# Retuned software pipeline of the adaLN/SSM/MoE kernel: three-deep decay buffer with an SBUF slot, single gate-row buffer, generic PSUM rings, finer FFN step slices and new schedule weights

A Trainium2 kernel in raw Bass, reviewed for correctness before it was run.

## The reference

~~~python
import numpy as np
import jax
import jax.numpy as jnp
def _softmax(x, axis=-1):
    return jax.nn.softmax(x, axis=axis)
def _gelu(x):
    return jax.nn.gelu(x, approximate=True)
def _silu(x):
    return jax.nn.silu(x)
def _sigmoid(x):
    return jax.nn.sigmoid(x)
def _layernorm(x, axis=-1, eps=1e-05):
    m = jnp.mean(x, axis=axis, keepdims=True)
    v = jnp.var(x, axis=axis, keepdims=True)
    return (x - m) / jnp.sqrt(v + eps)
def _scatter_add(tgt, idx, src, axis=0):
    return tgt.at[idx].add(src)
def _segment_sum(src, seg, n):
    return jax.ops.segment_sum(src, seg, n)
kernel_name = 'mk_adaln_d1_jaxref_r4_805883'
def setup_inputs(seed: int=0):
    np.random.seed(seed)
    _w = jnp.asarray
    def _L0_attn_setup():
        import jax, jax.numpy as jnp
        from jax import lax
        import numpy as np
        D_MODEL, D_STATE, D_CONV, DT_RANK = (512, 16, 4, 128)
        B, L = (2, 256)
        key = jax.random.key(seed)
        ks = jax.random.split(key, 6)
        return {'x': jax.random.normal(ks[0], (B, L, D_MODEL), dtype=jnp.float32), 'conv_w': jax.random.normal(ks[1], (D_MODEL, 1, D_CONV), dtype=jnp.float32) * 0.2, 'conv_b': jnp.zeros((D_MODEL,), dtype=jnp.float32), 'xproj_w': jax.random.normal(ks[2], (DT_RANK + 2 * D_STATE, D_MODEL), dtype=jnp.float32) * 0.02, 'dtproj_w': jax.random.normal(ks[3], (D_MODEL, DT_RANK), dtype=jnp.float32) * 0.05, 'dtproj_b': jnp.zeros((D_MODEL,), dtype=jnp.float32), 'A_log': jnp.zeros((D_MODEL, D_STATE), dtype=jnp.float32), 'D_skip': jnp.ones((D_MODEL,), dtype=jnp.float32)}
    _L0_attn_in = _L0_attn_setup()
    def _L0_ffn_setup():
        import jax, jax.numpy as jnp
        import numpy as np
        D = 512
        H_TOTAL = 2048
        E = 8
        K = 2
        HE = H_TOTAL // E
        B, S = (2, 512)
        key = jax.random.key(seed)
        ks = jax.random.split(key, 8)
        scale_up = 1.0 / np.sqrt(D)
        scale_dn = 1.0 / np.sqrt(HE)
        return {'x': jax.random.normal(ks[0], (B, S, D), dtype=jnp.float32), 'Wg1': jax.random.normal(ks[1], (E, D), dtype=jnp.float32) * 0.02, 'Wg2': jax.random.normal(ks[2], (E, E), dtype=jnp.float32) * 0.2, 'Wup': jax.random.uniform(ks[3], (E, HE, D), dtype=jnp.float32, minval=-scale_up, maxval=scale_up), 'bup': jax.random.uniform(ks[4], (E, HE), dtype=jnp.float32, minval=-scale_up, maxval=scale_up), 'Wdown': jax.random.uniform(ks[5], (E, D, HE), dtype=jnp.float32, minval=-scale_dn, maxval=scale_dn), 'bdown': jax.random.uniform(ks[6], (E, D), dtype=jnp.float32, minval=-scale_dn, maxval=scale_dn)}
    _L0_ffn_in = _L0_ffn_setup()
    _L0_c = _w((lambda *s: np.random.randn(*s).astype(np.float32) * 0.05)(4, 512))
    _L0_wmod = _w((lambda *s: np.random.randn(*s).astype(np.float32) * 0.05)(512, 6 * 512) * 512 ** (-0.5))
    _d = {'L0_attn_x': _L0_attn_in['x'], 'L0_attn_conv_w': _L0_attn_in['conv_w'], 'L0_attn_conv_b': _L0_attn_in['conv_b'], 'L0_attn_xproj_w': _L0_attn_in['xproj_w'], 'L0_attn_dtproj_w': _L0_attn_in['dtproj_w'], 'L0_attn_dtproj_b': _L0_attn_in['dtproj_b'], 'L0_attn_A_log': _L0_attn_in['A_log'], 'L0_attn_D_skip': _L0_attn_in['D_skip'], 'L0_ffn_Wg1': _L0_ffn_in['Wg1'], 'L0_ffn_Wg2': _L0_ffn_in['Wg2'], 'L0_ffn_Wup': _L0_ffn_in['Wup'], 'L0_ffn_bup': _L0_ffn_in['bup'], 'L0_ffn_Wdown': _L0_ffn_in['Wdown'], 'L0_ffn_bdown': _L0_ffn_in['bdown'], 'L0_c': _L0_c, 'L0_wmod': _L0_wmod}
    _x0 = _d['L0_attn_x']
    _d['L0_attn_x'] = jax.random.normal(jax.random.fold_in(jax.random.key(seed), 1), (4, 1024, 512), dtype=_x0.dtype)
    del _x0
    return _d
def reference(L0_attn_x, L0_attn_conv_w, L0_attn_conv_b, L0_attn_xproj_w, L0_attn_dtproj_w, L0_attn_dtproj_b, L0_attn_A_log, L0_attn_D_skip, L0_ffn_Wg1, L0_ffn_Wg2, L0_ffn_Wup, L0_ffn_bup, L0_ffn_Wdown, L0_ffn_bdown, L0_c, L0_wmod):
    def _L0_attn_ref(x, conv_w, conv_b, xproj_w, dtproj_w, dtproj_b, A_log, D_skip):
        import jax, jax.numpy as jnp
        from jax import lax
        import numpy as np
        D_MODEL, D_STATE, D_CONV, DT_RANK = (512, 16, 4, 128)
        B, L = (2, 256)
        b, l, d = x.shape
        k = conv_w.shape[-1]
        n = A_log.shape[-1]
        r = dtproj_w.shape[-1]
        xt = jnp.transpose(x, (0, 2, 1))
        xp = jnp.pad(xt, ((0, 0), (0, 0), (k - 1, 0)))
        u = lax.conv_general_dilated(xp, conv_w, window_strides=(1,), padding='VALID', feature_group_count=d) + conv_b[None, :, None]
        u_bld = jnp.transpose(u, (0, 2, 1))
        x_dbl = jnp.einsum('bld,ed->ble', u_bld, xproj_w)
        dt = x_dbl[..., :r]
        Bm = x_dbl[..., r:r + n]
        Cm = x_dbl[..., r + n:]
        delta = jax.nn.softplus(jnp.einsum('blr,dr->bld', dt, dtproj_w) + dtproj_b)
        A = -jnp.exp(A_log)
        deltaA = jnp.exp(delta[..., None] * A)
        deltaBu = delta[..., None] * Bm[:, :, None, :] * u_bld[..., None]
        def step(h, inp):
            dA, dBu, c = inp
            h = dA * h + dBu
            y = jnp.einsum('bdn,bn->bd', h, c)
            return (h, y)
        h0 = jnp.zeros((b, d, n), dtype=x.dtype)
        _, ys = lax.scan(step, h0, (jnp.transpose(deltaA, (1, 0, 2, 3)), jnp.transpose(deltaBu, (1, 0, 2, 3)), jnp.transpose(Cm, (1, 0, 2))))
        y = jnp.transpose(ys, (1, 0, 2)) + u_bld * D_skip
        return y
    def _L0_ffn_ref(x, Wg1, Wg2, Wup, bup, Wdown, bdown):
        import jax, jax.numpy as jnp
        import numpy as np
        D = 512
        H_TOTAL = 2048
        E = 8
        K = 2
        HE = H_TOTAL // E
        B, S = (2, 512)
        Bd, Sd, Dd = x.shape
        T = Bd * Sd
        xt = x.reshape(T, Dd)
        logits = jnp.tanh(xt @ Wg1.T) @ Wg2.T
        _, top_idx = jax.lax.top_k(logits, K)
        top_logits = jnp.take_along_axis(logits, top_idx, axis=1)
        top_scores = jax.nn.softmax(top_logits.astype(jnp.float32), axis=1).astype(logits.dtype)
        rows = jnp.arange(T)[:, None]
        scores = jnp.zeros_like(logits).at[rows, top_idx].set(top_scores)
        up = jnp.einsum('td,ehd->teh', xt, Wup) + bup
        h = jax.nn.silu(up)
        down = jnp.einsum('teh,eoh->teo', h, Wdown) + bdown
        out = jnp.einsum('te,teo->to', scores, down)
        return out.reshape(Bd, Sd, Dd)
    x = L0_attn_x
    mod = (_silu(L0_c) @ L0_wmod).reshape(L0_c.shape[0], 6, 1, -1)
    sa, ca, ga, sb, cb, gb = (mod[:, 0], mod[:, 1], mod[:, 2], mod[:, 3], mod[:, 4], mod[:, 5])
    ga = (2 * (ga >= 0) - 1) * jnp.maximum(jnp.abs(ga), 0.25)
    gb = (2 * (gb >= 0) - 1) * jnp.maximum(jnp.abs(gb), 0.25)
    h = _layernorm(x, axis=-1) * (1 + ca) + sa
    x = x + ga * _L0_attn_ref(h, L0_attn_conv_w, L0_attn_conv_b, L0_attn_xproj_w, L0_attn_dtproj_w, L0_attn_dtproj_b, L0_attn_A_log, L0_attn_D_skip)
    h = _layernorm(x, axis=-1) * (1 + cb) + sb
    x = x + gb * _L0_ffn_ref(h, L0_ffn_Wg1, L0_ffn_Wg2, L0_ffn_Wup, L0_ffn_bup, L0_ffn_Wdown, L0_ffn_bdown)
    return x
_drawn_inputs = setup_inputs
def setup_inputs(seed=0):
    import zlib
    import numpy as np
    out = dict(_drawn_inputs(seed))
    spreads = {'L0_attn_conv_b': (0.0, 0.294),
     'L0_attn_dtproj_b': (0.0, 0.8),
     'L0_attn_A_log': (0.0, 0.8),
     'L0_attn_D_skip': (1.0, 0.6)}
    factors = {'L0_attn_xproj_w': 4.319,
     'L0_attn_dtproj_w': 8.0,
     'L0_ffn_bup': 64.0,
     'L0_ffn_bdown': 8.0,
     'L0_ffn_Wup': 3.995,
     'L0_ffn_Wdown': 3.672}
    for name, (base, spread) in spreads.items():
        noise = np.random.default_rng([zlib.crc32(name.encode()), seed]).standard_normal(out[name].shape)
        drawn = base * np.exp(spread * noise) if base else spread * noise
        out[name] = jnp.asarray(drawn.astype(out[name].dtype))
    for name, factor in factors.items():
        out[name] = (out[name] * factor).astype(out[name].dtype)
    return out
~~~

## The kernel before

This version passed the check below.

Parts that the change does not touch are left out, as marked.

~~~python
import concourse.bass as bass
from concourse import mybir
from contextlib import ExitStack
T, D, NS, NC = 4096, 512, 16, 8
CT, FT = 512, 256
NE, NM = 8, 16
AHEAD, A_END, LAG, DEFER = 2, 0.95, 3, 8
WS = 1.7
EARLY, GAP, LOAD = 14, 2, 2
def adaln_kernel(nc, x, pvec, alog, ct, wmod, xpT, dtT, wg1T, wg2T, wupT, bup, wdT, bdn, out):
    f32, f32r, u32 = mybir.dt.float32, mybir.dt.float32r, mybir.dt.uint32
    ALU, ACT = mybir.AluOpType, mybir.ActivationFunctionType
    EPS = 1e-5
    ctx = ExitStack()
    with ctx:
        def sb(name, shape, dt=f32):
            return ctx.enter_context(nc.sbuf_tensor(name, shape, dt))
        ACC = sb("ACC", [128, 10, D])
        U = sb("U", [128, 4, CT])
        DELP = sb("DELP", [128, 2, 4, CT + 3])
        DEL = DELP[:, :, :, 3:CT + 3]
        DU = sb("DU", [128, 2, 4, CT])
        BR = sb("BR", [128, 2, CT])
        DB = sb("DB", [128, 3, CT])
        H = sb("H", [128, 2, 4, CT])
        G = sb("G", [128, 4, FT])
        TY = sb("TY", [128, 4 * FT])
        XH = sb("XH", [128, 4 * FT])
        TG = sb("TG", [NE, FT])
        TO = sb("TO", [128, D])
        TH = TY[:, 0:2 * FT].rearrange("p (s t) -> p s t", s=2)
        YS = TY[:, 2 * FT:4 * FT].rearrange("p (s t) -> p s t", s=2)
        SR = sb("SR", [128, 2, FT])
        H2H = sb("H2H", [128, 4, FT], f32r)
        H2L = sb("H2L", [128, 4, FT], f32r)
        WUH = sb("WUH", [128, 4, 2048], f32r)
        WUL = sb("WUL", [128, 4, 2048], f32r)
        WD = sb("WD", [128, NM, D])
        GB = sb("GB", [128, 2, D])
        XP = sb("XP", [128, 4, 160])
        DTP = sb("DTP", [128, D])
        PV = sb("PV", [128, 4, 7])
        BUP = sb("BUP", [128, NM])
        BUPH = sb("BUPH", [128, NM])
        AN = sb("AN", [128, 4, NS])
        CTX = sb("CTX", [128, 4, 4])
        SC = sb("SC", [128, 4, 4])
        MOD = sb("MOD", [128, 5, 4, 4])
        MT1 = sb("MT1", [128, 16])
        MT2 = sb("MT2", [128, 16])
        DGA = sb("DGA", [128, 4, 4])
        WG1 = sb("WG1", [128, 4, NE])
        WG2 = sb("WG2", [NE, NE])
        BDN = sb("BDN", [NE, D])
        ID = sb("ID", [128, 128])
        ONE = sb("ONE", [128, 1])
        MH = sb("MH", [128, 4])
        IO = sb("IO", [128, NE])
        CTM = sb("CTM", [128, 2, 4, NS])
        ST = sb("ST", [128, NS, 4])
        HC = sb("HC", [128, 4, 3])
        NA = [sb(f"NA{i}", [128, 4, k]) for i, k in enumerate((6, 2, 1, 1))]
        NF = [sb(f"NF{i}", [128, 2, k]) for i, k in enumerate((6, 2, 1, 1))]
        LG = sb("LG", [128, 2, NE])
        MX = sb("MX", [128, 2, NE])
        IX = sb("IX", [128, 2, NE], u32)
        IXF = sb("IXF", [128, 2, NE])
        DM = sb("DM", [128, 2])
        PE1 = sb("PE1", [128, 2])
        P1 = sb("P1", [128, 2])
        P2 = sb("P2", [128, 2])
        S1 = sb("S1", [128, 2, NE])
        S2 = sb("S2", [128, 2, NE])
        STT = sb("STT", [NE, 2, FT])
        banks = [ctx.enter_context(nc.psum_tensor(f"pb{i}", [128, 512], f32)) for i in range(8)]
        DA, HT, UP, DN = banks[0:2], banks[2:4], banks[4:6], banks[6:8]
        bscr = nc.dram_tensor("bscr", [NC, NS, CT], f32).ap()
        sscr = nc.dram_tensor("sscr", [2 * NC, NE, FT], f32).ap()
        gscr = nc.dram_tensor("gscr", [4, D], f32).ap()
        sems = {e: ctx.enter_context(nc.semaphore(f"s_{e}")) for e in ("pe", "act", "dve", "pool")}
        queue = {e: [] for e in ("pe", "act", "dve", "pool", "sp")}
        count = {}
        tick = {}
        def after(e, names):
            for name in names:
                s, v = tick[name]
                queue[e].append(lambda eng, s=s, v=v: eng.wait_ge(s, v))
        def op(e, name, fn, *names):
            after(e, names)
            count[e] = count.get(e, 0) + 1
            tick[name] = (sems[e], count[e])
            queue[e].append(lambda eng: fn(eng).then_inc(sems[e], 1))
        def dma(sem, name, dst, src, *names):
            after("sp", names)
            if sem not in sems:
                sems[sem] = ctx.enter_context(nc.semaphore(f"s_{sem}"))
            count[sem] = count.get(sem, 0) + 16
            tick[name] = (sems[sem], count[sem])
            queue["sp"].append(lambda eng: eng.dma_start(dst, src).then_inc(sems[sem], 16))
        held = {"h": [None, None], "u": [None, None]}
        turn = {"h": 1, "u": 1}
        def take(ring="u"):
            i = 1 - turn[ring]
            if held[ring][i] == "open":
                i = 1 - i
            turn[ring] = i
            last = held[ring][i]
            held[ring][i] = "open"
            assert last != "open"
            return (ring, i), (HT if ring == "h" else UP)[i], () if last is None else last
        def give(i, *names):
            held[i[0]][i[1]] = names
        def mm(bank, name, pairs, *names, each=()):
            after("pe", names)
            n = len(pairs)
            for k, (l, r) in enumerate(pairs):
                after("pe", each[k:k + 1])
                if k < n - 1:
                    queue["pe"].append(lambda eng, l=l, r=r, k=k: eng.matmul(bank, l, r, start=k == 0, stop=False))
                else:
                    op("pe", name, lambda eng: eng.matmul(bank, l, r, start=n == 1, stop=True))
        def tp(dst, src, name, *names):
            k = src.shape[0]
            op("pe", name, lambda eng: eng.transpose(dst, src, ID[0:k, 0:k]), *names)
        op("pool", "id0", lambda e: e.memset(ID[:], 0.0))
        op("pool", "id", lambda e: e.affine_select(out=ID[:], in_=ID[:], compare_op=ALU.not_equal, fill=1.0, base=0,
                                                   pattern=[[-1, 128]], channel_multiplier=1), "id0")
        op("pool", "one", lambda e: e.memset(ONE[:], 1.0))
# ... lines 129 to 133 left out
        WDv = WD[:].rearrange("p (g k) d -> p g k d", g=4)
        where = [WDv[:, 0], WDv[:, 1], WDv[:, 2], WDv[:, 3], DEL[:, 1], DU[:, 1]]
        dma("c", "ctx", CTX[:], ct)
        dma("x", ("x", 0), DU[:, 0], x_v[0])
        dma("c2", "pv", PV[:], pvec)
        dma("wm1", ("wm", 1), where[1], wm_v[1])
        dma("wm0", ("wm", 0), where[0], wm_v[0])
        dma("c3", "alog", AN[:], alog)
        dma("c4", "xp", XP[:], xpT.rearrange("(k p) e -> p k e", p=128))
        dma("c5", "dtp", DTP[:], dtT)
        dma("wm2", ("wm", 2), where[2], wm_v[2])
        dma("wm4", ("wm", 4), where[4], wm_v[4])
        dma("wm5", ("wm", 5), where[5], wm_v[5])
        dma("wm3", ("wm", 3), where[3], wm_v[3])
        dma("xa0", ("xa", 0, 0), ACC[:, 0:2], x_v[0][:, 0:2])
        dma("xa1", ("xa", 0, 1), ACC[:, 4:6], x_v[0][:, 2:4])
        dma("c6", "wg1", WG1[:], wg1T.rearrange("(k p) e -> p k e", p=128))
        dma("c7", "wg2", WG2[:], wg2T)
        dma("c8", "bup", BUP[:], bup)
        dma("c9", "bdn", BDN[:], bdn)
        op("act", "sc0", lambda e: e.activation(SC[:], CTX[:], ACT.Tanh, scale=0.5), "ctx")
        op("dve", "sc1", lambda e: e.scalar_tensor_tensor(out=SC[:], in0=SC[:], scalar=1.0, in1=CTX[:], op0=ALU.add,
                                                          op1=ALU.mult), "sc0", "ctx")
        op("dve", "sc", lambda e: e.tensor_scalar(SC[:], SC[:], 0.5, None, ALU.mult), "sc1")
        def clamp(src, dst, tmp, name, *names):
            op("dve", name + "a", lambda e: e.tensor_scalar(tmp, src, 0.0, 2.0, ALU.is_ge, ALU.mult), *names)
            op("dve", name + "b", lambda e: e.tensor_scalar(tmp, tmp, -1.0, None, ALU.add), name + "a")
            op("dve", name + "c", lambda e: e.tensor_tensor(dst, src, tmp, ALU.mult), name + "b")
            op("dve", name, lambda e: e.scalar_tensor_tensor(out=dst, in0=dst, scalar=0.25, in1=tmp, op0=ALU.max,
                                                             op1=ALU.mult), name + "c")
        def modulation(g, row, *names):
            box = {}
# ... lines 166 to 170 left out
            def copy():
                i, bank = box["i"]
                op("act", ("modr", g), lambda e: e.activation(row, bank[0:4, :], ACT.Copy), ("modp", g), *names)
                give(i, ("modr", g))
            def cols():
# ... lines 176 to 180 left out
            def store():
                i, bank = box["i"]
                dst = MOD[:, g].rearrange("p d b -> p (d b)")
                if g in (1, 4):
                    op("dve", ("mod", g), lambda e: e.tensor_scalar(dst, bank[:, 0:16], 1.0, None, ALU.add),
                       ("modt", g, 3))
                elif g == 2:
                    op("dve", "ga0", lambda e: e.tensor_copy(MT1[:], bank[:, 0:16]), ("modt", g, 3))
                    clamp(MT1[:], dst, MT2[:], "ga", "ga0")
                    op("dve", "dga", lambda e: e.tensor_tensor(
                        DGA[:], MOD[:, 2], PV[:, :, 6:7].to_broadcast([128, 4, 4]), ALU.mult), "ga", "pv")
                else:
                    op("dve", ("mod", g), lambda e: e.tensor_copy(dst, bank[:, 0:16]), ("modt", g, 3))
                give(i, "ga0" if g == 2 else ("mod", g))
            return [rows, copy, cols, store]
        GR0, GR1 = ACC[0:4, 8], ACC[0:4, 9]
        def gb_rows():
            i, bank, free = take()
            mm(bank[0:4, :], "gbp", [(SC[:, k, :], where[5][:, k, :]) for k in range(4)], ("wm", 5), "sc", *free)
            op("act", "gb0", lambda e: e.activation(GR0, bank[0:4, :], ACT.Copy), "gbp")
            give(i, "gb0")
        def gb_clamp():
            clamp(GR0, GR0, GR1, "gb", "gb0")
            dma("gs", "gs", gscr, GR0, "gb")
        def decay():
            op("act", "an0", lambda e: e.activation(AN[:], AN[:], ACT.Exp), "alog")
            op("dve", "an", lambda e: e.tensor_scalar(AN[:], AN[:], -1.0, None, ALU.mult), "an0")
        def late():
            op("dve", "buph", lambda e: e.tensor_scalar(BUPH[:], BUP[:], 0.5, None, ALU.mult), "bup")
        def gbload(b):
            w = () if b < 2 else (("to", 4 * (b - 1) - 1, 1),)
            dma(f"gb{b % 2}", ("gb", b), GB[:, b % 2], gscr[b:b + 1, :].to_broadcast([128, D]), "gs", *w)
        def SA(g, dt, c):
            return MOD[:, g, dt, c // 2:c // 2 + 1]
        def PVc(dt, k):
            return PV[:, dt, k:k + 1]
        def weights():
            wu_v = wupT.rearrange("(k p) (h n) -> k h p n", p=128, h=2)
            def piece(i):
                k, h = divmod(i, 2)
                src, sl = (XH, TY)[h][:], slice(h * 1024, h * 1024 + 1024)
                dma(f"wu{h}", ("wu", i), src, wu_v[k, h], *((("wlo", i - 2),) if i > 1 else ()))
                op("act", ("whi", i), lambda e: e.activation(WUH[:, k, sl], src, ACT.Copy), ("wu", i))
                op("dve", ("wlo", i), lambda e: e.tensor_tensor(WUL[:, k, sl], src, WUH[:, k, sl].bitcast(f32),
                                                                ALU.subtract), ("whi", i), ("wu", i))
            def down_weights(g):
                dma(f"wd{g}", ("wd", g), WDv[:, g], wdT.rearrange("(g k p) o -> g p k o", p=128, k=4)[g], ("modp", g))
                if g < 2:
                    gbload(g)
            th = []
            for i in range(8):
                th.append((4, lambda i=i: piece(i)))
                if i < 4:
                    th.append((.1, lambda i=i: down_weights(i)))
            return th
        def tile_of(c, j):
            return ACC[:, 2 * (c % 2) + j] if j < 2 else ACC[:, 4 + 2 * (c % 3) + j - 2]
        def norm_stats(key, tiles, free, BS, MV, RS, NMR):
            n = len(tiles)
            def one(j):
                ap, w = tiles[j]
                op("dve", (key, "bs", j), lambda e: e.bn_stats(BS[:, j], ap), w, *free)
                op("dve", (key, "mv", j), lambda e: e.bn_aggr(MV[:, j], BS[:, j]), (key, "bs", j))
            def second():
                op("pool", (key, "r0"), lambda e: e.tensor_scalar(RS[:, 0:n, 0], MV[:, 0:n, 1], EPS, None, ALU.add),
                   (key, "mv", n - 1))
                op("pool", (key, "rs"), lambda e: e.tensor_tensor(RS[:, 0:n, 0], RS[:, 0:n, 0], MH[:, 0:n], ALU.pow),
                   (key, "r0"))
                op("pool", (key, "n0"), lambda e: e.tensor_tensor(NMR[:, 0:n, 0], MV[:, 0:n, 0], RS[:, 0:n, 0], ALU.mult),
                   (key, "rs"))
                op("pool", (key, "nm"), lambda e: e.tensor_scalar(NMR[:, 0:n, 0], NMR[:, 0:n, 0], -1.0, 1.0, ALU.mult,
                                                                  ALU.mult), (key, "n0"))
            return [lambda j=j: one(j) for j in range(n)] + [second]
        def load_x(c):
            dma("x", ("x", c), DU[:, c % 2], x_v[c],
                *(("gbp",) if c == 1 else (("dbu", c - 2, NS - 1, 3),)))
        def part_a(c):
            th = []
            a = c % 2
            HM, XN = DELP[:, a], DU[:, a]
            DTT, BCT = XN[:, 3], XN[0:32, 2]
            old = () if c < 2 else (("da", c - 2, NS - 1, 3), ("dbu", c - 2, NS - 1, 3))
            if c == 1:
                old = (("modp", 4),)
            if c > 1:
                th.append((LOAD, lambda: load_x(c)))
            box = {}
            th += [(.7, f) for f in norm_stats(("A", c), [(XN[:, j], ("x", c)) for j in range(4)],
                                               (("A", c - 1, "xn", 3),) if c else (), *NA)]
            th.append((GAP, lambda: None))
            def xn(j):
                op("act", ("A", c, "xn", j), lambda e: e.activation(XN[:, j], XN[:, j], ACT.Identity,
                                                                    scale=NA[2][:, j], bias=NA[3][:, j]),
                   (("A", c), "nm"))
# ... lines 275 to 289 left out
            def ev(dt):
                i, bank = box[dt]
                op("act", ("A", c, "hm", dt), lambda e: e.activation(HM[:, dt, 3:515], bank[:], ACT.Identity,
                                                                     scale=SA(1, dt, c), bias=SA(0, dt, c)),
                   ("A", c, "tr", dt, 3), ("mod", 1), ("mod", 0), *old)
# ... lines 295 to 347 left out
            def dz(dt):
                i, bank, free = take("h")
                box["z", dt] = (i, bank)
                mm(bank[:], ("A", c, "dz", dt), [(DTP[:, dt * 128:dt * 128 + 128], DTT)], "dtp",
                   ("A", c, "dtt"), *free)
            def sp(dt):
                i, bank = box["z", dt]
                op("act", ("A", c, "ab", dt), lambda e: e.activation(XN[:, dt], bank[:], ACT.Abs, bias=PVc(dt, 5)),
# ... lines 356 to 365 left out
            def ln():
                for dt in range(4):
                    op("act", ("A", c, "ln", dt), lambda e, dt=dt: e.activation(XN[:, dt], XN[:, dt], ACT.Ln,
                                                                                bias=ONE[:, 0:1]),
                       ("A", c, "ex", dt), "one")
            th.append((4, ln))
            def fin(dt):
                op("pool", ("del", c, dt), lambda e: e.tensor_tensor(DEL[:, a, dt], DEL[:, a, dt], XN[:, dt],
                                                                     ALU.add), ("A", c, "ln", dt), ("A", c, "m", dt))
            def fin2(dt):
                op("dve", ("du", c, dt), lambda e: e.scalar_tensor_tensor(
                    out=DU[:, a, dt], in0=DEL[:, a, dt], scalar=SA(2, dt, c), in1=U[:, dt], op0=ALU.mult,
                    op1=ALU.mult), ("del", c, dt), "ga")
                op("act", ("ud", c, dt), lambda e: e.activation(U[:, dt], U[:, dt], ACT.Copy,
                                                                scale=DGA[:, dt, c // 2:c // 2 + 1]),
                   ("du", c, dt), "dga", ("A", c, "dtp"))
            for dt in range(4):
                th.append((1, lambda dt=dt: fin(dt)))
            for dt in range(4):
                th.append((1, lambda dt=dt: fin2(dt)))
            return th
        br_next = [0]
        def want_br(N):
            while br_next[0] <= min(N, NC * NS - 1):
                M = br_next[0]
                c, n = divmod(M, NS)
                if ("bw", c) not in tick or (M >= 2 and ("dbu", *divmod(M - 2, NS), 3) not in tick):
                    return
                w = () if M < 2 else (("dbu", *divmod(M - 2, NS), 3),)
                dma(f"br{M % 2}", ("br", c, n), BR[:, M % 2], bscr[c, n:n + 1, :].to_broadcast([128, CT]),
                    ("bw", c), *w)
                br_next[0] += 1
        def flip(c, n, j, src, *ready):
            k, bank, w = take("h")
            for dt in range(4):
                tp(bank[:, dt * 128:dt * 128 + 128], src[:, dt, j * 128:j * 128 + 128], ("flip", c, n, j, dt),
                   *ready, *w)
                w = ()
            return k, bank
        def add_term(c, n, j, k):
            acc = tile_of(c, j)
            k, bank = k
            s = 1.0 if n < 0 else CTM[:, c % 2, j, n:n + 1]
            op("dve", ("acc", c, n, j), lambda e: e.scalar_tensor_tensor(out=acc, in0=bank[:], scalar=s, in1=acc,
                                                                         op0=ALU.mult, op1=ALU.add),
               ("flip", c, n, j, 3), ("ctm", c) if n < 0 else ("acc", c, n - 1, j))
            give(k, ("acc", c, n, j))
        def load_acc(c, h):
            t = (4 + 2 * (c % 3)) if h else 2 * (c % 2)
            w = [("out", c - 2 - h, 2 * h + j) for j in range(2) if c >= 2 + h]
            if (c, h) == (2, 1):
                w = ["gs"]
            dma(f"xa{h}", ("xa", c, h), ACC[:, t:t + 2], x_v[c][:, 2 * h:2 * h + 2], *w)
        def feed(c, k):
            if k >= 4 * NS:
                c, k = c + 1, k - 4 * NS
            if c == NC or ("da", c, k // 4, k % 4) in tick or ("del", c, k % 4) not in tick:
                return
            n, dt = divmod(k, 4)
            a, kk = c % 2, (c * NS + n) * 4 + dt
            want_br(c * NS + n)
            w = () if kk < 3 else (("scan", *divmod((kk - 3) // 4, NS), (kk - 3) % 4),)
            v = () if kk < 2 else (("scan", *divmod((kk - 2) // 4, NS), (kk - 2) % 4),)
            op("act", ("da", c, n, dt), lambda e: e.activation(DA[kk % 2][:], DEL[:, a, dt], ACT.Exp,
                                                               scale=AN[:, dt, n:n + 1]), ("del", c, dt), "an", *v)
            op("pool", ("dbu", c, n, dt), lambda e: e.tensor_tensor(DB[:, kk % 3], DU[:, a, dt],
                                                                    BR[:, (c * NS + n) % 2], ALU.mult),
               ("du", c, dt), ("br", c, n), *w)
        def scan(c, n, dt):
            kk = (c * NS + n) * 4 + dt
            ini = 0.0 if c % 2 == 0 else ST[:, n, dt:dt + 1]
            w = () if c * NS + n < 2 else (("flip", *divmod(c * NS + n - 2, NS), 3, 3),)
            op("dve", ("scan", c, n, dt), lambda e: e.tensor_tensor_scan(
                H[:, n % 2, dt], DA[kk % 2][:], DB[:, kk % 3], ini, ALU.mult, ALU.add), ("da", c, n, dt),
               ("dbu", c, n, dt), *w, *((("st", c - 1, n),) if c % 2 else ()))
        def scan_chunk(c, background):
            ks = {}
            for k in range(AHEAD):
                feed(c, k)
            ks[0] = flip(c, -1, 0, U, ("ud", c, 3), ("xa", c, 0), ("xa", c, 1))
            for n in range(NS):
                for q in range(4):
                    if q == 0:
                        want_br(c * NS + n + 1)
                    scan(c, n, q)
                    if 4 * n + q + AHEAD < 4 * NS:
                        feed(c, 4 * n + q + AHEAD)
                    add_term(c, n - 1, q, ks[q])
                    if q < 3:
                        ks[q + 1] = flip(c, n - 1, q + 1, U if n == 0 else H[:, (n - 1) % 2], ("scan", c, n - 1, 3)
                                         if n else ("ud", c, 3))
                    else:
                        ks[0] = flip(c, n, 0, H[:, n % 2], ("scan", c, n, 3))
                    if q == 1 and n > 0 and c % 2 == 0:
                        state(c, n - 1)
                    background((4 * n + q + 1) / 64)
            for k in range(AHEAD):
                feed(c, 4 * NS + k)
            for q in range(4):
                add_term(c, NS - 1, q, ks[q])
                if q < 3:
                    ks[q + 1] = flip(c, NS - 1, q + 1, H[:, (NS - 1) % 2], ("scan", c, NS - 1, 3))
            if c % 2 == 0:
                state(c, NS - 1)
        def state(c, n):
            op("act", ("st", c, n), lambda e: e.activation(ST[:, n], H[:, n % 2, :, CT - 1], ACT.Copy),
               ("scan", c, n, 3))
        XN2 = XH[:].rearrange("p (j d) -> p j d", j=2)
        H2F = XH[:].rearrange("p (j d t) -> p d j t", j=2, d=4)
        H2V = [z[:].rearrange("p d (j t) -> p d j t", j=2) for z in (H2H, H2L)]
        def part_f(c, s):
            th = []
            F = ("F", c, s)
            cs = 2 * c + s
            j0 = 2 * s
            box = {}
            th += norm_stats(F, [(tile_of(c, j0 + j), ("acc", c, NS - 1, j0 + j)) for j in range(2)],
                             () if cs == 0 else (("F", *divmod(cs - 1, 2), "xn", 1),), *NF)
            def xn(j):
                w = (("wlo", 7),) if cs == 0 else (("F", *divmod(cs - 1, 2), "hl"), ("F", *divmod(cs - 1, 2), "g1"))
                op("act", (*F, "xn", j), lambda e: e.activation(XN2[:, j], tile_of(c, j0 + j), ACT.Identity,
                                                                scale=NF[2][:, j], bias=NF[3][:, j]),
                   (F, "nm"), *w)
# ... lines 489 to 498 left out
            def ev(dt):
                i, bank = box[dt // 2]
                op("act", (*F, "h", dt), lambda e: e.activation(H2F[:, dt], bank[:, dt % 2 * FT:(dt % 2 + 1) * FT].rearrange("p (j t) -> p j t", j=2),
                                                                ACT.Identity, scale=SA(4, dt, c), bias=SA(3, dt, c)),
                   (*F, "tr", dt // 2 * 2 + 1, 1), ("mod", 4), ("mod", 3))
# ... lines 504 to 536 left out
            def r31():
                op("dve", (*F, "dm"), lambda e: e.tensor_tensor(DM[:], MX[:, :, 1], MX[:, :, 0], ALU.subtract),
                   (*F, "mx", 1))
                for j in range(2):
                    op("dve", (*F, "ix", j), lambda e, j=j: e.max_index(IX[:, j], MX[:, j], LG[:, j]),
                       (*F, "mx", j))
                op("act", (*F, "e1"), lambda e: e.activation(PE1[:], DM[:], ACT.Exp), (*F, "dm"))
            def r4():
                op("dve", (*F, "ixf"), lambda e: e.tensor_copy(IXF[:], IX[:]), (*F, "ix", 1))
                op("dve", (*F, "p0"), lambda e: e.tensor_scalar(P1[:], PE1[:], 1.0, None, ALU.add), (*F, "e1"))
            def r41():
                op("dve", (*F, "p1"), lambda e: e.reciprocal(P1[:], P1[:]), (*F, "p0"))
            def r42():
                op("dve", (*F, "p2"), lambda e: e.tensor_tensor(P2[:], PE1[:], P1[:], ALU.mult), (*F, "p1"))
                for j in range(2):
                    op("dve", (*F, "s1", j), lambda e, j=j: e.tensor_scalar(
                        S1[:, j], IO[:], IXF[:, j, 0:1], P1[:, j:j + 1], ALU.is_equal, ALU.mult), (*F, "p1"),
                       (*F, "ixf"), "io")
            def r43():
                for j in range(2):
                    op("dve", (*F, "s2", j), lambda e, j=j: e.tensor_scalar(
                        S2[:, j], IO[:], IXF[:, j, 1:2], P2[:, j:j + 1], ALU.is_equal, ALU.mult), (*F, "p2"))
            def r44():
                op("dve", (*F, "s"), lambda e: e.tensor_tensor(S1[:], S1[:], S2[:], ALU.add), (*F, "s2", 1),
                   (*F, "s1", 1))
            def r5():
# ... lines 563 to 567 left out
            def r52():
                i, bank = box["r5"]
                pv = () if cs < 2 else (("sw", cs - 2), ("bm", cs - 2, 1))
                op("act", (*F, "stt"), lambda e: e.activation(STT[:, s], bank[0:NE, 0:FT], ACT.Copy), (*F, "st", 1),
                   *pv)
                give(i, (*F, "stt"))
                dma("sw", ("sw", cs), sscr[cs], STT[:, s], (*F, "stt"))
            def srload(e):
                w = (("ys", cs, 2 * (e - 2) + 1),) if e >= 2 else (() if cs == 0 else (("ys", cs - 1, 2 * e + 13),))
                dma(f"sr{e % 2}", ("sr", cs, e), SR[:, e % 2], sscr[cs, e:e + 1, :].to_broadcast([128, FT]),
                    ("sw", cs), *w)
            pre = th + [r1, r12, r2, r22, r3, r31, r4, r41, r42, r43, r44, r5, r52]
            def up(m):
                i, bank, free = take()
                box["u", m] = (i, bank)
                sl = slice(m * 128, m * 128 + 128)
                pairs = []
                for k in range(4):
                    pairs += [(WUH[:, k, sl], H2H[:, k]), (WUH[:, k, sl], H2L[:, k]), (WUL[:, k, sl], H2H[:, k])]
                mm(bank[:, 0:FT], ("up", cs, m), pairs, (*F, "hh"), (*F, "hl"), ("wlo", 7), *free)
            def act1(m):
                i, bank = box["u", m]
                w = () if cs * NM + m < 2 else (("g", *divmod(cs * NM + m - 2, NM)),)
                op("act", ("th", cs, m), lambda e: e.activation(TH[:, m % 2], bank[:, 0:FT], ACT.Tanh, scale=0.5,
                                                                bias=BUPH[:, m:m + 1]), ("up", cs, m), "buph", *w, *((("wlo", 7),) if cs == 0 else ()))
                op("dve", ("ys", cs, m), lambda e: e.scalar_tensor_tensor(
                    out=YS[:, m % 2], in0=bank[:, 0:FT], scalar=BUP[:, m:m + 1], in1=SR[:, (m // 2) % 2],
                    op0=ALU.add, op1=ALU.mult), ("th", cs, m), ("sr", cs, m // 2), *w)
                give(i, ("th", cs, m), ("ys", cs, m))
                if m % 2 and m // 2 + 2 < NE:
                    srload(m // 2 + 2)
            def act2(m):
                op("act", ("t1", cs, m), lambda e: e.activation(TH[:, m % 2], TH[:, m % 2], ACT.Copy, scale=0.5,
                                                                bias=0.5), ("th", cs, m))
                w = () if cs * NM + m < 4 else (("dn", *divmod(cs * NM + m - 4, NM), 1),)
                op("pool", ("g", cs, m), lambda e: e.tensor_tensor(G[:, m % 4], TH[:, m % 2], YS[:, m % 2], ALU.mult),
                   ("t1", cs, m), ("ys", cs, m), *w)
            def down(m):
                for j in range(2):
                    if m == 0:
                        w = () if cs == 0 else (("to", cs - 1, j),)
                        op("pe", ("bm", cs, j), lambda eng, j=j: eng.matmul(
                            DN[j][:], STT[:, s, j * 128:j * 128 + 128], BDN[:], start=True, stop=False),
                           "bdn", (*F, "stt"), *w)
                    op("pe", ("dn", cs, m, j), lambda eng, j=j: eng.matmul(
                        DN[j][:], G[:, m % 4, j * 128:j * 128 + 128], WD[:, m], start=False, stop=m == NM - 1),
                       ("g", cs, m), ("wd", m // 4))
            def post(j):
                op("dve", ("to", cs, j), lambda e: e.tensor_tensor(TO[:], DN[j][:], GB[:, (c // 2) % 2], ALU.mult),
                   ("dn", cs, NM - 1, j), ("gb", c // 2), *((("fin", cs - 1 + j, 1 - j),) if cs + j else ()))
                acc = tile_of(c, j0 + j)
                op("pool", ("fin", cs, j), lambda e: e.tensor_tensor(acc, acc, TO[:], ALU.add), ("to", cs, j))
                r0 = c * CT + (j0 + j) * 128
                dma(f"o{j0 + j}", ("out", c, j0 + j), out[r0:r0 + 128, :], acc, ("fin", cs, j))
            def finish():
                for j in range(2):
                    post(j)
                if cs % 4 == 3 and cs // 4 + 2 < 4:
                    gbload(cs // 4 + 2)
                if c + 2 + s < NC:
                    load_acc(c + 2 + s, s)
            return pre, split, srload, up, act1, act2, down, finish
        parts = [part_f(*divmod(cs, 2)) for cs in range(2 * NC)]
        stream = weights()
        marks = [len(stream)]
        for f in parts[0][0]:
            stream.append((1, f))
        def step(M):
            def at(k):
                return (parts[k // NM], k % NM) if 0 <= k < 2 * NC * NM else (None, 0)
            p, m = at(M)
            if p and m == 0:
                p[1]()
                p[2](0)
            q, k = at(M - 1)
            if q:
                q[4](k)
            if p and m == 0:
                p[2](1)
            q, k = at(M - 2)
            if q:
                q[5](k)
            q, k = at(M - LAG)
            if q:
                q[6](k)
                if k == NM - 1:
                    q[7]()
        for M in range(2 * NC * NM + LAG):
            cs, m = divmod(M, NM)
            start_at = NM - DEFER if cs % 2 else NM - EARLY
            if m == start_at and cs + 1 < 2 * NC:
                nxt = list(parts[cs + 1][0])
                per = len(nxt) / (NM - start_at)
                owed = 0
                if cs % 2:
                    marks.append(len(stream))
            stream.append((WS, lambda M=M: step(M)))
            if M < 2 * NC * NM:
                stream.append((3 - WS, lambda p=parts[cs], m=m: p[3](m)))
            if m >= start_at and cs + 1 < 2 * NC:
                owed += per
                while nxt and (owed >= .999 or m == NM - 1):
                    stream.append((.1, nxt.pop(0)))
                    owed -= 1
        marks.append(len(stream))
        state_of = {"at": 0}
        def run_to(c, part):
            lo, hi = (0, marks[0]) if c == 0 else (marks[c - 1], marks[c])
            total = sum(w for w, _ in stream[lo:hi])
            done = sum(w for w, _ in stream[lo:state_of["at"]])
            while state_of["at"] < hi and done < total * part:
                w, f = stream[state_of["at"]]
                f()
                done += w
                state_of["at"] += 1
        start = [t for _, t in part_a(0)]
        R = [TO[0:4, :], G[0:4, 0:2].rearrange("p a t -> p (a t)"), G[0:4, 2:4].rearrange("p a t -> p (a t)")]
# ... lines 685 to 694 left out
        load_acc(2, 1)
        for c in range(NC):
            ath = part_a(c + 1) if c + 1 < NC else []
            total, box = sum(w for w, _ in ath), [0, 0.0]
            def background(part):
                run_to(c, part)
                while box[0] < len(ath) and box[1] < total * min(1.0, part / A_END):
                    ath[box[0]][1]()
                    box[1] += ath[box[0]][0]
                    box[0] += 1
            scan_chunk(c, background)
        for _, t in stream[state_of["at"]:]:
            t()
        for j in range(4):
            for c in (NC - 1,):
                after("sp", (("out", c, j),))
        after("sp", (("bw", NC - 1), ("sw", 2 * NC - 1)))
        block = ctx.enter_context(nc.Block())
        @block.sync
        def _(eng):
            for f in queue["sp"]:
                f(eng)
        @block.gpsimd
# ... lines 718 to 721 left out
        def _(eng):
            for f in queue["act"]:
                f(eng)
        @block.vector
# ... lines 726 to 732 left out
def kernel(L0_attn_x, L0_attn_conv_w, L0_attn_conv_b, L0_attn_xproj_w, L0_attn_dtproj_w, L0_attn_dtproj_b,
# ... lines 734 to 759 left out
    for name, a in ins.items():
        a = np.ascontiguousarray(a)
        arrays[f"in_{name}"] = a
        args.append(nc.dram_tensor(f"in_{name}", a.shape, mybir.dt.from_np(a.dtype), kind="ExternalInput").ap())
    args.append(nc.dram_tensor("out_0", (T, D), mybir.dt.float32, kind="ExternalOutput").ap())
# ... lines 765 to 768 left out
~~~

## The change

The decay factors of the scan get a third slot, `DAS` in SBUF, next to the two PSUM banks, so that ScalarE and GpSimd can run three scans ahead (`AHEAD=3`). The space comes from holding one row of the output gate instead of two and reloading it every four FFN half-chunks. The PSUM rings are generalised to any length. Each FFN step is cut into three weighted pieces so that its matmuls interleave more evenly with the scan.

~~~diff
--- before.py
+++ after.py
@@ -3,11 +3,22 @@
 from contextlib import ExitStack
 T, D, NS, NC = 4096, 512, 16, 8
 CT, FT = 512, 256
 NE, NM = 8, 16
-AHEAD, A_END, LAG, DEFER = 2, 0.95, 3, 8
-WS = 1.7
-EARLY, GAP, LOAD = 14, 2, 2
+AHEAD, A_END, LAG, DEFER = 2, 0.98, 3, 12
+VAR = 0
+Q1, Q2, QS = 0, 0, 0
+WA, WB, WC = .7, 1.1, 1.2
+EARLY, GAP, LOAD = 14, 2, 4
+AHEAD=3
+LOAD=3
+GAP=3
+A_END=0.98
+DEFER=10
+EARLY=16
+WA=0.9
+WB=1.1
+WC=1.4
 def adaln_kernel(nc, x, pvec, alog, ct, wmod, xpT, dtT, wg1T, wg2T, wupT, bup, wdT, bdn, out):
     f32, f32r, u32 = mybir.dt.float32, mybir.dt.float32r, mybir.dt.uint32
     ALU, ACT = mybir.AluOpType, mybir.ActivationFunctionType
     EPS = 1e-5
@@ -35,9 +46,10 @@
         H2L = sb("H2L", [128, 4, FT], f32r)
         WUH = sb("WUH", [128, 4, 2048], f32r)
         WUL = sb("WUL", [128, 4, 2048], f32r)
         WD = sb("WD", [128, NM, D])
-        GB = sb("GB", [128, 2, D])
+        GB = sb("GB", [128, D])
+        DAS = sb("DAS", [128, CT])
         XP = sb("XP", [128, 4, 160])
         DTP = sb("DTP", [128, D])
         PV = sb("PV", [128, 4, 7])
         BUP = sb("BUP", [128, NM])
@@ -72,9 +84,13 @@
         S1 = sb("S1", [128, 2, NE])
         S2 = sb("S2", [128, 2, NE])
         STT = sb("STT", [NE, 2, FT])
         banks = [ctx.enter_context(nc.psum_tensor(f"pb{i}", [128, 512], f32)) for i in range(8)]
-        DA, HT, UP, DN = banks[0:2], banks[2:4], banks[4:6], banks[6:8]
+        nb = 2 if VAR == 0 else 1
+        DA = [b[:] for b in banks[0:nb]] + [DAS[:]]
+        rings = {"h": banks[2:4] if VAR != 1 else banks[1:4], "u": banks[4:6] if VAR != 2 else [banks[1], banks[4], banks[5]]}
+        DN = banks[6:8]
+        ND = len(DA)
         bscr = nc.dram_tensor("bscr", [NC, NS, CT], f32).ap()
         sscr = nc.dram_tensor("sscr", [2 * NC, NE, FT], f32).ap()
         gscr = nc.dram_tensor("gscr", [4, D], f32).ap()
         sems = {e: ctx.enter_context(nc.semaphore(f"s_{e}")) for e in ("pe", "act", "dve", "pool")}
@@ -96,19 +112,17 @@
                 sems[sem] = ctx.enter_context(nc.semaphore(f"s_{sem}"))
             count[sem] = count.get(sem, 0) + 16
             tick[name] = (sems[sem], count[sem])
             queue["sp"].append(lambda eng: eng.dma_start(dst, src).then_inc(sems[sem], 16))
-        held = {"h": [None, None], "u": [None, None]}
-        turn = {"h": 1, "u": 1}
+        held = {r: [None] * len(rings[r]) for r in rings}
+        turn = {r: len(rings[r]) - 1 for r in rings}
         def take(ring="u"):
-            i = 1 - turn[ring]
-            if held[ring][i] == "open":
-                i = 1 - i
+            n = len(rings[ring])
+            i = next(k % n for k in range(turn[ring] + 1, turn[ring] + n + 1) if held[ring][k % n] != "open")
             turn[ring] = i
             last = held[ring][i]
             held[ring][i] = "open"
-            assert last != "open"
-            return (ring, i), (HT if ring == "h" else UP)[i], () if last is None else last
+            return (ring, i), rings[ring][i], () if last is None else last
         def give(i, *names):
             held[i[0]][i[1]] = names
         def mm(bank, name, pairs, *names, each=()):
             after("pe", names)
@@ -207,10 +221,10 @@
             op("dve", "an", lambda e: e.tensor_scalar(AN[:], AN[:], -1.0, None, ALU.mult), "an0")
         def late():
             op("dve", "buph", lambda e: e.tensor_scalar(BUPH[:], BUP[:], 0.5, None, ALU.mult), "bup")
         def gbload(b):
-            w = () if b < 2 else (("to", 4 * (b - 1) - 1, 1),)
-            dma(f"gb{b % 2}", ("gb", b), GB[:, b % 2], gscr[b:b + 1, :].to_broadcast([128, D]), "gs", *w)
+            w = () if b == 0 else (("to", 4 * b - 1, 1),)
+            dma("gbl", ("gb", b), GB[:], gscr[b:b + 1, :].to_broadcast([128, D]), "gs", *w)
         def SA(g, dt, c):
             return MOD[:, g, dt, c // 2:c // 2 + 1]
         def PVc(dt, k):
             return PV[:, dt, k:k + 1]
@@ -224,10 +238,10 @@
                 op("dve", ("wlo", i), lambda e: e.tensor_tensor(WUL[:, k, sl], src, WUH[:, k, sl].bitcast(f32),
                                                                 ALU.subtract), ("whi", i), ("wu", i))
             def down_weights(g):
                 dma(f"wd{g}", ("wd", g), WDv[:, g], wdT.rearrange("(g k p) o -> g p k o", p=128, k=4)[g], ("modp", g))
-                if g < 2:
-                    gbload(g)
+                if g == 0:
+                    gbload(0)
             th = []
             for i in range(8):
                 th.append((4, lambda i=i: piece(i)))
                 if i < 4:
@@ -424,10 +438,10 @@
             n, dt = divmod(k, 4)
             a, kk = c % 2, (c * NS + n) * 4 + dt
             want_br(c * NS + n)
             w = () if kk < 3 else (("scan", *divmod((kk - 3) // 4, NS), (kk - 3) % 4),)
-            v = () if kk < 2 else (("scan", *divmod((kk - 2) // 4, NS), (kk - 2) % 4),)
-            op("act", ("da", c, n, dt), lambda e: e.activation(DA[kk % 2][:], DEL[:, a, dt], ACT.Exp,
+            v = () if kk < ND else (("scan", *divmod((kk - ND) // 4, NS), (kk - ND) % 4),)
+            op("act", ("da", c, n, dt), lambda e: e.activation(DA[kk % ND], DEL[:, a, dt], ACT.Exp,
                                                                scale=AN[:, dt, n:n + 1]), ("del", c, dt), "an", *v)
             op("pool", ("dbu", c, n, dt), lambda e: e.tensor_tensor(DB[:, kk % 3], DU[:, a, dt],
                                                                     BR[:, (c * NS + n) % 2], ALU.mult),
                ("du", c, dt), ("br", c, n), *w)
@@ -435,9 +449,9 @@
             kk = (c * NS + n) * 4 + dt
             ini = 0.0 if c % 2 == 0 else ST[:, n, dt:dt + 1]
             w = () if c * NS + n < 2 else (("flip", *divmod(c * NS + n - 2, NS), 3, 3),)
             op("dve", ("scan", c, n, dt), lambda e: e.tensor_tensor_scan(
-                H[:, n % 2, dt], DA[kk % 2][:], DB[:, kk % 3], ini, ALU.mult, ALU.add), ("da", c, n, dt),
+                H[:, n % 2, dt], DA[kk % ND], DB[:, kk % 3], ini, ALU.mult, ALU.add), ("da", c, n, dt),
                ("dbu", c, n, dt), *w, *((("st", c - 1, n),) if c % 2 else ()))
         def scan_chunk(c, background):
             ks = {}
             for k in range(AHEAD):
@@ -601,10 +615,10 @@
                                                                 bias=0.5), ("th", cs, m))
                 w = () if cs * NM + m < 4 else (("dn", *divmod(cs * NM + m - 4, NM), 1),)
                 op("pool", ("g", cs, m), lambda e: e.tensor_tensor(G[:, m % 4], TH[:, m % 2], YS[:, m % 2], ALU.mult),
                    ("t1", cs, m), ("ys", cs, m), *w)
-            def down(m):
-                for j in range(2):
+            def down(m, half):
+                for j in (half,):
                     if m == 0:
                         w = () if cs == 0 else (("to", cs - 1, j),)
                         op("pe", ("bm", cs, j), lambda eng, j=j: eng.matmul(
                             DN[j][:], STT[:, s, j * 128:j * 128 + 128], BDN[:], start=True, stop=False),
@@ -612,19 +626,19 @@
                     op("pe", ("dn", cs, m, j), lambda eng, j=j: eng.matmul(
                         DN[j][:], G[:, m % 4, j * 128:j * 128 + 128], WD[:, m], start=False, stop=m == NM - 1),
                        ("g", cs, m), ("wd", m // 4))
             def post(j):
-                op("dve", ("to", cs, j), lambda e: e.tensor_tensor(TO[:], DN[j][:], GB[:, (c // 2) % 2], ALU.mult),
+                op("dve", ("to", cs, j), lambda e: e.tensor_tensor(TO[:], DN[j][:], GB[:], ALU.mult),
                    ("dn", cs, NM - 1, j), ("gb", c // 2), *((("fin", cs - 1 + j, 1 - j),) if cs + j else ()))
                 acc = tile_of(c, j0 + j)
                 op("pool", ("fin", cs, j), lambda e: e.tensor_tensor(acc, acc, TO[:], ALU.add), ("to", cs, j))
                 r0 = c * CT + (j0 + j) * 128
                 dma(f"o{j0 + j}", ("out", c, j0 + j), out[r0:r0 + 128, :], acc, ("fin", cs, j))
             def finish():
                 for j in range(2):
                     post(j)
-                if cs % 4 == 3 and cs // 4 + 2 < 4:
-                    gbload(cs // 4 + 2)
+                if cs % 4 == 3 and cs // 4 < 3:
+                    gbload(cs // 4 + 1)
                 if c + 2 + s < NC:
                     load_acc(c + 2 + s, s)
             return pre, split, srload, up, act1, act2, down, finish
         parts = [part_f(*divmod(cs, 2)) for cs in range(2 * NC)]
@@ -634,25 +648,39 @@
             stream.append((1, f))
         def step(M):
             def at(k):
                 return (parts[k // NM], k % NM) if 0 <= k < 2 * NC * NM else (None, 0)
-            p, m = at(M)
-            if p and m == 0:
-                p[1]()
-                p[2](0)
-            q, k = at(M - 1)
-            if q:
-                q[4](k)
-            if p and m == 0:
-                p[2](1)
-            q, k = at(M - 2)
-            if q:
-                q[5](k)
-            q, k = at(M - LAG)
-            if q:
-                q[6](k)
-                if k == NM - 1:
-                    q[7]()
+            def a1():
+                q, k = at(M - 1)
+                if q:
+                    q[4](k)
+                if M % NM == 0 and at(M)[0]:
+                    at(M)[0][2](1)
+            def a2():
+                q, k = at(M - 2)
+                if q:
+                    q[5](k)
+            def sp():
+                q, k = at(M)
+                if q and k == 0:
+                    q[1]()
+                    q[2](0)
+            def dn(h):
+                q, k = at(M - LAG)
+                if q:
+                    q[6](k, h)
+                    if h and k == NM - 1:
+                        q[7]()
+            def up():
+                q, k = at(M)
+                if q:
+                    q[3](k)
+            own = [[lambda: dn(0)], [lambda: dn(1)], [up], []]
+            own[Q2].insert(0, a2)
+            own[Q1].insert(0, a1)
+            own[QS].insert(0, sp)
+            own[2] += own.pop()
+            return own
         for M in range(2 * NC * NM + LAG):
             cs, m = divmod(M, NM)
             start_at = NM - DEFER if cs % 2 else NM - EARLY
             if m == start_at and cs + 1 < 2 * NC:
@@ -660,11 +688,10 @@
                 per = len(nxt) / (NM - start_at)
                 owed = 0
                 if cs % 2:
                     marks.append(len(stream))
-            stream.append((WS, lambda M=M: step(M)))
-            if M < 2 * NC * NM:
-                stream.append((3 - WS, lambda p=parts[cs], m=m: p[3](m)))
+            for w, own in zip((WA, WB, WC), step(M)):
+                stream.append((w, lambda own=own: [f() for f in own]))
             if m >= start_at and cs + 1 < 2 * NC:
                 owed += per
                 while nxt and (owed >= .999 or m == NM - 1):
                     stream.append((.1, nxt.pop(0)))
~~~

## The check

The check is the build for the chip, then a run in the instruction-level simulator with its race detector on. The run must end, and the outputs must be finite and agree with the reference within bounds. The ways it can end:

A. it passes
B. a data race: two accesses to the same memory (SBUF, PSUM or DRAM) that nothing orders, a PSUM bank conflict among them
C. a semaphore race: a wait that different increments can meet, or an increment or clear that is not ordered with a wait and can change what the wait sees
D. deadlock or hang: instructions wait on each other for ever, whether the build finds the cycle, the simulator stops, or the run times out
E. NaN or inf turns up in an output or on the way
F. wrong values: finite, but they differ from the reference by more than the check allows
G. a read of memory that was never written or still holds another tile's data, or an access out of bounds
H. the build refuses the kernel: no space, an operand or instruction that the hardware rules do not allow, or a check of the builder such as low-precision accumulation
I. the chip stops the program with an error

## The review, before the run

**Method.** `after` looks names up in `tick` when the code is emitted, so every wait points at an operation emitted earlier. The engine queues keep emission order, so no cycle of waits can form. The risks are a name not yet registered and an order that was only implied by queue position.

**Decay ring.** `da(kk)` writes `DA[kk % ND]` with ND = 3 and waits `scan(kk-3)`. That scan is emitted just before `feed(4n+q+3)`, and also before the feeds at the chunk end. Banks 0 and 1 and `DAS` each have one writer and one reader, so this is safe. `DB` has three slots and the same wait. `br(M)` waits `dbu(M-2, 3)`, which is already registered at the longer lead.

**GB.** `gbload(b)` waits `("to", 4*b - 1, 1)`, the last DVE reader of the old row, registered just above it in `finish`. That `to` has itself waited for the previous load, so `gbl` never has two loads in flight. Loads b = 1, 2, 3 come at cs = 3, 7, 11, before `to(4b, 0)`. Safe.

**FFN step.** The order stays split, srload(0), act1, srload(1), act2, down 0, down 1, finish, up. `bm(cs, j)` still follows `to(cs-1, j)`. `G` still waits `dn(m-4, 1)`. With EARLY = 16 the next `pre` starts after the split of the same step, so `hl` is registered. With DEFER = 10 the mark falls at m = 6, after the `finish` at m = 2 that issues `load_acc`.

**Rings.** `take` picks the next bank that is not open, as before for length 2. The hidden lines could still name `HT` or `UP`, but the visible code goes through `take`.

**H against `state` (least trust).** `state(c, n)` is a ScalarE read of `H[:, n % 2, :, CT - 1]`, covering all four dt. The next writer of that half is `scan(c, n+2, 0)` on VectorE. Its waits are `da(n+2,0)`, `dbu(n+2,0)`, `flip(c,n,3,3)` and, for odd c only, `("st", c - 1, n + 2)`. Nothing names `st(c, n)`.

With AHEAD = 2, `da(n+2,0)` was fed at trip (n+1, q=2), after `state(c, n)` at (n+1, q=1). In-order ScalarE then made the `da` wait cover the state copy.

With AHEAD = 3, `feed(c, 4*(n+1) + 1 + 3)` emits `da(n+2,0)` at (n+1, q=1), above the `state` line in the same trip. The copy now has a higher ScalarE tick than the one the scan waits for. `scan(c, n+2, 0)` may write column 511 of dt 0 while `st(c, n)` reads it. The scans for dt = 1, 2, 3 still wait on later `da` ticks and are covered.

**Accidental edges.** For c = 2, 4, 6 the three background slots between the two carry about 5.3 units of stream against roughly 3.7 per step. At least one `act1` falls there, and its `ys` on VectorE waits a later `th` on ScalarE, which orders the pair.

For c = 0 the stream is only `weights()`: 32.4 units, 0.506 per slot. The later pieces start at 4.1, 8.2, 12.3, 16.4, 20.4 and so on. The windows are [0.506(4k+1), 0.506(4k+4)), for example [2.53, 4.05) and [28.9, 30.4). No piece falls in any of them.

That leaves `part_a(1)`. Near the end, at k = 14, it emits only `fin` and `fin2`. Their ScalarE input `ln` was emitted earlier unless the total weight exceeds about 131. The first window, k = 1, holds `GAP` or ScalarE-only work. Some state/scan pairs in chunk 0 therefore have no path between them.

The values would probably be right in practice, since the copy is short and the scan writes column 511 last. A race detector does not depend on that luck.

**Numerics and space.** `DAS` holds the same fp32 exponentials and takes exactly the space that `GB` gave up. It is written before it is read.

A 0.12, B 0.79, C 0.01, D 0.01, E 0.01, F 0.02, G 0.01, H 0.03, I 0.00

Forecast: B

## The result

The version failed with a data race.

~~~text
RaceCondition: Single-core race (core 0)
WRITE(H) without proper synchronization with prior op READ(H) which is Activation instruction #50, but this WRITE is only synchronized with Activation instructions through #49.
Prior Instruction I-4646 : ACT Activation wait:S[s_dve]>=62 out=[dt.float32@ST_set:[[64, 128], [1, 4]]] in=[dt.float32@H_set+511:[[4096, 128], [512, 4]], 0, 1, 0] func=ActivationFunctionType.Copy  update:S[s_act]++1
Current Instruction I-9758 : DVE TensorScalarPtr wait:S[s_pe]>=84 out=[dt.float32@H_set:[[4096, 128], [1, 512]]] in=[dt.float32@DAS_set:[[512, 128], [1, 512]], 0, dt.float32@DB_set+1024:[[1536, 128], [1, 512]]] op0=AluOpType.mult reverse0=False op1=AluOpType.add reverse1=False apply_transpose=False is_tensor_scalar_addr=False is_scalar_tensor_tensor=True is_tensor_tensor_scan=True negate_second_output=False  update:S[s_dve]++1
~~~

## The repair

A later version passed the same check. Against the failing version:

~~~diff
--- before.py
+++ after.py
@@ -1,29 +1,20 @@
 import concourse.bass as bass
 from concourse import mybir
 from contextlib import ExitStack
 T, D, NS, NC = 4096, 512, 16, 8
 CT, FT = 512, 256
 NE, NM = 8, 16
-AHEAD, A_END, LAG, DEFER = 2, 0.98, 3, 12
+AHEAD, A_END, LAG, DEFER = 2, 0.98, 3, 10
 VAR = 0
 Q1, Q2, QS = 0, 0, 0
-WA, WB, WC = .7, 1.1, 1.2
-EARLY, GAP, LOAD = 14, 2, 4
-AHEAD=3
-LOAD=3
-GAP=3
-A_END=0.98
-DEFER=10
-EARLY=16
-WA=0.9
-WB=1.1
-WC=1.4
+WA, WB, WC = 0.9, 1.1, 1.4
+EARLY, GAP, LOAD = 16, 3, 3
 def adaln_kernel(nc, x, pvec, alog, ct, wmod, xpT, dtT, wg1T, wg2T, wupT, bup, wdT, bdn, out):
     f32, f32r, u32 = mybir.dt.float32, mybir.dt.float32r, mybir.dt.uint32
     ALU, ACT = mybir.AluOpType, mybir.ActivationFunctionType
     EPS = 1e-5
     ctx = ExitStack()
     with ctx:
         def sb(name, shape, dt=f32):
             return ctx.enter_context(nc.sbuf_tensor(name, shape, dt))
         ACC = sb("ACC", [128, 10, D])
@@ -443,18 +434,20 @@
             op("act", ("da", c, n, dt), lambda e: e.activation(DA[kk % ND], DEL[:, a, dt], ACT.Exp,
                                                                scale=AN[:, dt, n:n + 1]), ("del", c, dt), "an", *v)
             op("pool", ("dbu", c, n, dt), lambda e: e.tensor_tensor(DB[:, kk % 3], DU[:, a, dt],
                                                                     BR[:, (c * NS + n) % 2], ALU.mult),
                ("du", c, dt), ("br", c, n), *w)
         def scan(c, n, dt):
             kk = (c * NS + n) * 4 + dt
             ini = 0.0 if c % 2 == 0 else ST[:, n, dt:dt + 1]
             w = () if c * NS + n < 2 else (("flip", *divmod(c * NS + n - 2, NS), 3, 3),)
+            if c * NS + n >= 2 and divmod(c * NS + n - 2, NS)[0] % 2 == 0:
+                w += (("st", *divmod(c * NS + n - 2, NS)),)
             op("dve", ("scan", c, n, dt), lambda e: e.tensor_tensor_scan(
                 H[:, n % 2, dt], DA[kk % ND], DB[:, kk % 3], ini, ALU.mult, ALU.add), ("da", c, n, dt),
                ("dbu", c, n, dt), *w, *((("st", c - 1, n),) if c % 2 else ()))
         def scan_chunk(c, background):
             ks = {}
             for k in range(AHEAD):
                 feed(c, k)
             ks[0] = flip(c, -1, 0, U, ("ud", c, 3), ("xa", c, 0), ("xa", c, 1))
             for n in range(NS):
~~~

## Which parts matter

Each of these was run through the same check:

- only the part of the repair at lines 7 to 20 (from `AHEAD, A_END, LAG, DEFER = 2, 0.98, 3, 12`) of the failing version: passed the check
- only the part of the repair at lines 452 to 452 (from `op("dve", ("scan", c, n, dt), lambda e: e.tensor_tensor_scan(`) of the failing version: passed the check

## Why

**Fault.** `state(c, n)` is a ScalarE copy that reads `H[:, n % 2, :, CT - 1]`, so it touches all four dt. The next writer of that half is `scan(c, n+2, dt)` on VectorE. In an even chunk the failing version gives that scan waits on `da`, `dbu` and `flip(c, n, 3, 3)`. The `st` wait is added only under `if c % 2`, and it names `("st", c - 1, n)`, which protects `ST` and not `H`. None of that scan's waits names `("st", c, n)`.

The order had come from ScalarE emission order, through the `da` wait. With `AHEAD=3`, `feed(c, 4 * n + q + AHEAD)` at trip n=1, q=1 has k = 4+1+3 = 8 and emits `da(c, 2, 0)`. Only after that, in the same trip, does `if q == 1 and n > 0 and c % 2 == 0` emit `state(c, 0)`. The calls between them, `add_term` and `flip`, put nothing on ScalarE. The copy's tick is therefore exactly one above the tick the scan waits for.

**Tool message.** These numbers match.
- The read is of `H_set+511` and writes `ST_set` with no offset, so it is `st` with n=0.
- The write goes to `H_set` with no offset, so dt=0 and n is even. Its initial value is an immediate, so c is even.
- Its inputs are `DAS_set` and `DB_set+1024`, both slot 2, so kk % 3 = 2.
- `scan(0, 2, 0)` has kk = 8 and 8 % 3 = 2. Chunk 6 has the same remainder, but the chunks before it hold 64 `da` operations each, far past #50.

So #50 is `st(0, 0)`. The scan reaches only #49, which the emission order makes `da(0, 2, 0)`.

Only dt=0 was exposed. `da` for dt=1, 2 and 3 is fed at q=2, q=3 and the next trip, all after the copy. At the chunk boundary the guard `< 4 * NS` and the later feeds also keep `da` behind the copy.

**Repair.** Each of its two parts passed the check alone, so either is sufficient.

The constants block differs in net effect in one value only: `AHEAD` goes from 3 to 2. `LOAD`, `GAP`, `A_END`, `DEFER`, `EARLY`, `WA`, `WB` and `WC` end at the values they already had, so they are not what mended it. With 2, k = 8 is fed at n=1, q=2, after `state(0, 0)`. The `da` wait covers the copy again. The order is real, because ScalarE is in order, but it still depends on where `feed` stands relative to `state`.

The other part adds `w += (("st", *divmod(c * NS + n - 2, NS)),)` whenever step `c * NS + n - 2`, the previous user of that half of `H`, lies in an even chunk. It names the reader directly and holds for either `AHEAD`. It is the sturdier cure, and neither part merely silences the check.

`DAS`, the third decay slot, the single `GB` row, the ring code and the split step are unchanged in the passing versions. They are not the cause. The third slot's part is indirect: it is what makes a lead of three usable.

**Not settled.** The tool stopped at one pair, so whether other dt=0 pairs in chunks 0, 2, 4 and 6 also lacked a path is not shown. Larger values of `AHEAD` together with the explicit wait were not run.

## On a chip

The ordering is missing on a chip too: the Trainium skill's architecture page says the engines are independent and meet only through semaphores. If the scan overtook the copy, `ST[:, 0, 0]` would carry the wrong state into chunk 1 and the output would be silently wrong. From the code the loss looks unlikely, since the copy directly follows the `da` the scan needs and the scan reaches column 511 last, but no chip run is shown.

## The review in hindsight

The review named the fault, the letter and the pair of instructions before the run. The deciding step was to list the waits of `scan(c, n+2, 0)` against the readers of that half of `H`, and to see "Nothing names `st(c, n)`". It then recomputed the trip in which `da(n+2,0)` is emitted for both values of `AHEAD`: q=2 before and q=1 after, which puts it above the `state` line. The tool's #50 and #49 are that one-tick gap.

It also predicted that dt=0 alone was exposed, which the emission order confirms. It went on to look for accidental edges and placed the surviving race in chunk 0, where the tool found it.

Two side statements remain unproved. One is that an `act1` always closes the window in chunks 2, 4 and 6. The other is that "The values would probably be right in practice". Neither was needed for the forecast.

## What to carry to other kernels

When a prefetch distance or lead changes, recheck every ordering that rests on a neighbour's semaphore tick rather than on a named wait, because moving one emission past another on the same engine can drop the cover. For each buffer that is reused, list all its readers, small side copies included, and ask which wait of the next writer names each one. Here an explicit wait on the reader passed at the new distance, and restoring the old distance passed without it.
